# A change to a kernel

A Trainium2 kernel in raw Bass. Each change is traced through the code before it is run; then its result is given, and at the end why.

## The inputs

From the reference program:

~~~python
kernel_name = 'mk_decoder_postln_d1_seqx_r4_8b5b1a'
~~~

The reference program's inputs, by name, type and shape:

~~~text
x: float32 [16, 256, 256]
ctx_768: float32 [16, 256, 192]
L0_attn_mu_k: float32 [256]
L0_attn_mu_v: float32 [256]
L0_attn_mu_r: float32 [256]
L0_attn_Wk: float32 [256, 256]
L0_attn_Wv: float32 [256, 256]
L0_attn_Wr: float32 [256, 256]
L0_attn_W_out: float32 [256, 256]
L0_attn_w: float32 [256]
L0_attn_u: float32 [256]
L0_xattn_Wq: float32 [256, 256]
L0_xattn_bq: float32 [256]
L0_xattn_Wk: float32 [192, 256]
L0_xattn_bk: float32 [256]
L0_xattn_Wv: float32 [192, 256]
L0_xattn_bv: float32 [256]
L0_xattn_Wo: float32 [256, 256]
L0_xattn_bo: float32 [256]
L0_ffn_w_gate: float32 [16, 256]
L0_ffn_w1_e: float32 [16, 128, 256]
L0_ffn_w3_e: float32 [16, 128, 256]
L0_ffn_w2_e: float32 [16, 256, 128]
L0_ffn_w1_s: float32 [256, 256]
L0_ffn_w3_s: float32 [256, 256]
L0_ffn_w2_s: float32 [256, 256]
~~~

## The kernel

This version passes the check below. Parts that the changes do not touch are left out, as marked.

~~~python
from contextlib import ExitStack
import numpy as np
import concourse.bass as bass
from concourse import mybir
F32 = mybir.dt.float32
F32R = mybir.dt.float32r
ACT = mybir.ActivationFunctionType
ALU = mybir.AluOpType
AX = mybir.AxisListType
P = 128
L, TOK, D = 16, 256, 256
CKV = 192
CP = CKV // 2
NT = TOK // P
ND = D // P
HEADS, HD = 16, 16
HG = P // HD
E, F = 16, 128
GROUPS, TOPG, TOPK = 4, 2, 4
EG = E // GROUPS
BLK = E + 2
SCALE = float(HD) ** -0.5
CLAMP = 10000.0
EPS = 1e-5
HB = 2 * HD
QUAD = 4
RING = 6
PAIRS = L * HEADS // 2
class Event:
    def __init__(self, sem, per):
        self.sem, self.per = sem, per
    def at(self, l, k=None):
        return l * self.per + (self.per if k is None else k)
ROUTER_SIGNALS = [0, 6, 15, 17]
SELECTED = 14
PLANNED = 14
class Epoch:
    def __init__(self, k, first, steps, pair):
        self.k, self.first, self.steps, self.pair = k, first, steps, pair
        self.last = first + steps - 1
        self.blocks = NT * TOPK * steps + E
        self.pairs = self.blocks // 2
        self.cap = steps * TOK + P
        self.fill = steps * NT + 1
        self.dump = E * self.cap
EPOCHS = [Epoch(0, 0, 9, 0), Epoch(1, 9, 6, 44)]
DENSE = L - 1
ROUTED = sum(e.pairs for e in EPOCHS)
UNITS = ROUTED + E
EPOCH_OF = [e for e in EPOCHS for _ in range(e.steps)]
PAIR_EPOCH = [e for e in EPOCHS for _ in range(e.pairs)]
PLANS = {e.last + 2: e for e in EPOCHS}
# ... lines 53 to 60 stand in the diff
SPARE = DENSE * TOK * TOPK
LAST_T = {TAIL: 0, TAIL + 1: 1, TAIL + 2: 2, TAIL + 4: 3, TAIL + 5: 4, TAIL + 9: 5, TAIL + 10: 6, TAIL + 11: 8}
LAST_NORM = TAIL + 3
LAST_ROUTER = {TAIL + 6: 0, TAIL + 7: 1, TAIL + 8: 2}
LAST_COUNT, LAST_TURN, LAST_TABLES = TAIL + 1, TAIL + 5, TAIL + 6
LAST_PLAN = {TAIL + 2: 0, TAIL + 3: 1, TAIL + 4: 2}
FIRST = TAIL - START
LOADED = [START + EPOCHS[0].pairs + 6 + 7 * j // 4 for j in range(NT * EPOCHS[0].steps)]
LOADED += [START + ROUTED + 5 + j for j in range(NT * EPOCHS[1].steps)]
LOAD_AT = {u: j for j, u in enumerate(LOADED)}
COMBINED = [u + 2 for u in LOADED]
HALF_AT = {u: j for j, u in enumerate(COMBINED)}
WIDE = NT * EPOCHS[0].steps
WIDE_AT = {COMBINED[j] - 1: j for j in range(WIDE, NT * DENSE)}
RSQRT_AT = {COMBINED[NT * l + 1] + 2: l for l in range(DENSE)}
NORM_AT = {COMBINED[NT * (l + LATE)] + 1: l for l in range(DENSE - LATE)}
STORE_AT = {COMBINED[NT * (l + LATE)] + 2: l for l in range(DENSE - LATE)}
SUMMED = START + UNITS + 4
END = max(COMBINED[-1] + 2, SUMMED) + 1
VECS = ["mu_k", "mu_v", "mu_r", "w", "u", "bq", "bk"]
def decoder_layer(nc, x, xT, ctxT, vecs, rows, wproj, wctx, wo, w1, w3, w2, wg, ident, sel, sel2, picks, below, out):
    Xs = [nc.dram_tensor(f"Xs{e.k}", (e.dump + P, ROW), F32).ap() for e in EPOCHS]
    Yt = nc.dram_tensor("Yt", (SPARE, D), F32).ap()
    Base = nc.dram_tensor("Base", (L, P, NT, D), F32).ap()
    with ExitStack() as ctx:
        def sb(name, shape, dt=F32):
            return ctx.enter_context(nc.sbuf_tensor(name, shape, dt))
        def bank(name):
            return ctx.enter_context(nc.psum_tensor(name, [P, 512], F32))
        def sem(name):
            return ctx.enter_context(nc.semaphore(name))
        def event(name, per=1):
            return Event(sem(name), per)
        Wp = sb("Wp", [P, 5, ND, D])
        WK, WV, WR, WOUT, WQ = range(5)
        Wo = sb("Wo", [P, ND, D])
        Wc = sb("Wc", [CP, 2, 2, D])
        W13 = sb("W13", [P, ND, BLK, 2, F])
        W2 = sb("W2", [P, BLK, D])
        Wg = sb("Wg", [P, ND, E])
        idn = sb("idn", [P, P])
        selh = sb("selh", [HEADS, ND, P])
        lower = sb("lower", [P, E, E])
        ahead = sb("ahead", [P, P])
        heads_of = sb("heads_of", [P, P // HD])
        mask = sb("mask", [P, 2])
        ones = sb("ones", [P, P])
        numb = sb("numb", [P, 2 * E])
        index = sb("index", [P, 1])
        vec = sb("vec", [P, len(VECS), ND])
        bo_row = sb("bo_row", [P, D])
        decay = sb("decay", [P, ND])
# ... lines 113 to 121 left out
        cT = sb("cT", [CP, 2, 2, TOK])
# ... lines 123 to 154 left out
        dests = sb("dests", [P, IDS, 2], mybir.dt.uint32)
# ... lines 156 to 192 left out
        def score_banks(n):
            return four[:, 2:4] if n < QUADS and n % 2 else bS
# ... lines 195 to 215 left out
        s_ctx = [sem("s_ctx0"), sem("s_ctx1")]
# ... lines 217 to 237 left out
        d_z1 = event("d_z1")
# ... lines 239 to 244 left out
        p_k = event("p_k")
# ... lines 246 to 314 left out
        STEPS = range(-2, L)
        TAILS = range(TAIL, END)
        def gu_bank(i):
            return bT if i >= FIRST and i % 2 else bY
        def x_bank(i):
            return bM if i > FIRST and i % 2 else bC
        def late(i):
            return i + 1 >= FIRST
        def hid(i):
            return Sc[:, 0, 0, i % 2].rearrange("p (b f) -> p b f", b=2) if i >= FIRST else hidb[:, :, :]
# ... lines 325 to 328 left out
        def plan_bank(e):
            return bM if e.last + 3 < L else bO
        def slot_done(k):
            return p_slot.at(k - FIRST)
        @block.sync
        def _(sp):
# ... lines 335 to 343 left out
            def load_context(l):
                if l >= 2:
                    sp.wait_ge(p_v.sem, p_v.at(l - 2))
                sp.dma_start(cT[:, l % 2], ctxT[l].rearrange("(j p) t -> p j t", p=CP)).then_inc(s_ctx[l % 2], 16)
# ... lines 348 to 352 left out
            sp.dma_start(Wc[:, :, :, :], wctx.rearrange("w (j p) d -> p w j d", p=CP)).then_inc(s_att, 16)
# ... lines 354 to 411 left out
            def slot(s, g):
                a, b, t, u = s + 1, s + 2, s - 1, slot_of(s, g)
                i = u - START
# ... lines 415 to 418 left out
                if 0 <= a < L and 0 <= b < L and g == 4:
                    if s + 3 < L:
                        load_turned(s + 3)
                    load_context(b)
                if 0 <= a < L and 0 <= b < L and g == 5:
# ... lines 424 to 429 left out
                if 0 <= t < L and g == 7:
                    sp.wait_ge(d_acc.sem, d_acc.at(t))
                    sp.dma_start(Base[t], stg[:, :, :]).then_inc(s_base, 16)
            def tail(u):
                i = u - START
                if i == FIRST:
# ... lines 436 to 448 left out
            sp.dma_start(out[DENSE].rearrange("(t p) d -> p t d", p=P), stg[:, :, :]).then_inc(s_last, 16)
            for l in range(DENSE - LATE, DENSE):
                store(l)
            for p in range(OUTS):
                sp.wait_ge(s_out[p], 16 * ((DENSE + OUTS - 1 - p) // OUTS))
            sp.wait_ge(s_last, 16)
        @block.tensor
        def _(pe):
            mm = pe.matmul
            def proj(dst, w, src, n):
                for m in range(ND):
                    for j in range(n):
                        last = mm(dst[:, m, :], w[:, j, m * P:(m + 1) * P], src[:, j, :], start=(j == 0), stop=(j == n - 1))
                return last
            def token_proj(dst, w, src, n):
                for t in range(NT):
                    for j in range(n):
                        last = mm(dst[:, t, :], src[:, j, t * P:(t + 1) * P], w[:, j, :], start=(j == 0), stop=(j == n - 1))
                return last
            def turn(dst, src):
                for j in range(ND):
                    for t in range(NT):
                        last = pe.transpose(dst[:, j, t * P:(t + 1) * P], src[:, t, j * P:(j + 1) * P], idn[:, :])
                return last
            M, N = cols(bM), cols(bU)
            def first_part(s, n):
                if n == 0:
                    if s == 0:
                        pe.wait_ge(s_wk, 16)
                    else:
                        pe.wait_ge(a_q.sem, a_q.at(s - 1))
                    pe.wait_ge(g_mix.sem, g_mix.at(s, 1))
                    proj(M, Wp[:, WK], mix[:, 0], ND).then_inc(p_kvr.sem, 1)
                elif n == 1:
                    if s == 0:
                        pe.wait_ge(s_att, 32)
                    pe.wait_ge(g_mix.sem, g_mix.at(s, 2))
                    pe.wait_ge(a_ek.sem, a_ek.at(s))
                    proj(M, Wp[:, WV], mix[:, 1], ND).then_inc(p_kvr.sem, 1)
                elif n == 2:
                    pe.wait_ge(g_mix.sem, g_mix.at(s, 3))
                    pe.wait_ge(d_ekv.sem, d_ekv.at(s))
                    proj(M, Wp[:, WR], mix[:, 2], ND).then_inc(p_kvr.sem, 1)
            def context_v(s):
                if s >= 2:
                    pe.wait_ge(d_slots.sem, d_slots.at(s - 2))
                if s + 1 < L:
                    pe.wait_ge(a_thr.sem, a_thr.at(s + 1))
                if s in PLANS:
                    pe.wait_ge(d_plan.sem, d_plan.at(PLANS[s].k, 1))
                for t in range(NT):
                    for j in range(2):
                        last = mm(M[:, t, :], cT[:, s % 2, j, t * P:(t + 1) * P], Wc[:, 1, j, :], start=(j == 0), stop=(j == 1))
                last.then_inc(p_v.sem, 1)
            def project_out(s):
                if s:
# ... lines 505 to 517 stand in the diff
                pe.wait_ge(d_x1.sem, d_x1.at(s))
                pe.wait_ge(a_k.sem, a_k.at(s))
                if s - 1 in PLANS:
                    pe.wait_ge(d_rows.sem, d_rows.at(PLANS[s - 1].k))
                turn(M, x1).then_inc(p_x1T.sem, 1)
            def project_q(s):
                pe.wait_ge(a_x1T.sem, a_x1T.at(s))
                proj(M, Wp[:, WQ], x1T, ND).then_inc(p_q.sem, 1)
            def t_chunk(s, n):
                if n == 0:
                    if s:
                        pe.wait_ge(d_acc.sem, d_acc.at(s - 1))
                    pe.wait_ge(d_rr.sem, d_rr.at(s))
                    for t in range(NT):
                        last = pe.transpose(bU[0:HEADS, t * P:(t + 1) * P], rr[:, t], idn[:, :])
                    last.then_inc(p_rT.sem, 1)
                elif n == 1:
                    pe.wait_ge(a_rT.sem, a_rT.at(s))
                    pe.wait_ge(s_selh, 1)
                    for i in range(ND):
                        last = mm(N[:, i, :], selh[:, i, :], rT[:, :], start=True, stop=True)
                    last.then_inc(p_R.sem, 1)
                elif n == 2:
                    pe.wait_ge(d_ao.sem, d_ao.at(s))
                    if s == 0:
                        pe.wait_ge(s_wo, 16)
                    token_proj(N, Wo, ao, ND).then_inc(p_wo.sem, 1)
                elif n == 3:
                    pe.wait_ge(d_x2.sem, d_x2.at(s))
                    turn(N, x2[:, s % 2]).then_inc(p_x2T.sem, 1)
                elif n == 4:
                    pe.wait_ge(a_x2T.sem, a_x2T.at(s))
                    for t in range(NT):
                        for j in range(ND):
                            last = mm(bU[:, t * E:(t + 1) * E], x2T[:, j, t * P:(t + 1) * P], Wg[:, j, :], start=(j == 0), stop=(j == ND - 1))
                    last.then_inc(p_gate.sem, 1)
                elif n in (5, 6):
                    c = n - 5
                    if s == 0:
                        pe.wait_ge(s_ffn, 16 * 5)
                    if c:
                        pe.wait_ge(d_sh2.sem, d_sh2.at(s, 1))
                    else:
                        pe.wait_ge(a_gate.sem, a_gate.at(s))
                    for w in range(2):
                        for j in range(ND):
                            last = mm(N[:, w, :], W13[:, j, c, w, :], x2T[:, j, :], start=(j == 0), stop=(j == ND - 1))
                    last.then_inc(p_sg.sem, 1)
                elif n == 7:
                    if s == 0:
                        pe.wait_ge(s_small, 1)
                    if s + 3 < L:
                        pe.wait_ge(a_thr.sem, a_thr.at(s + 3))
                    elif s + 2 < L:
                        pe.wait_ge(a_q.sem, a_q.at(s + 2))
                    elif s + 1 < L:
# ... lines 574 to 578 left out
                    mm(bM[:, 0:E], ahead[:, :], picked[:, 0, :], start=True, stop=fresh)
                    if not fresh:
                        mm(bM[:, 0:E], ones[:, :], taken[:, s % 2, :], start=False, stop=True)
                    mm(bM[:, E:2 * E], ahead[:, :], picked[:, 1, :], start=True, stop=False)
                    last = mm(bM[:, E:2 * E], ones[:, :], picked[:, 0, :], start=False, stop=fresh)
                    if not fresh:
                        last = mm(bM[:, E:2 * E], ones[:, :], taken[:, s % 2, :], start=False, stop=True)
                    last.then_inc(p_pos.sem, 1)
                elif n == 8:
                    pe.wait_ge(d_sh2.sem, d_sh2.at(s, 2))
                    for t in range(NT):
                        for c in range(2):
                            last = mm(N[:, t, :], stg[:, c, t * P:(t + 1) * P], W2[:, c, :], start=(c == 0), stop=(c == 1))
                    last.then_inc(p_sy.sem, 1)
            def fold_bv():
# ... lines 594 to 600 left out
                for i in range(ND):
                    last = mm(N[:, 1, :], Sc[:, 1, 1, 0, i * P:(i + 1) * P], Wo[:, i, :], start=(i == 0), stop=(i == ND - 1))
                last.then_inc(p_bv.sem, 1)
            def count(e):
                pe.wait_ge(d_slots.sem, d_slots.at(e.last))
                if e.last + 3 < L:
                    pe.wait_ge(a_thr.sem, a_thr.at(e.last + 3))
                else:
                    pe.wait_ge(a_o.sem, a_o.at(L - 1))
                mm(plan_bank(e)[:, 0:E], ones[:, :], taken[:, (e.last + 1) % 2, :], start=True, stop=True).then_inc(p_cnt.sem, 1)
            def turn_plan(e):
                if e.last + 3 < L:
# ... lines 613 to 617 left out
            def score(n, m, t):
                s, g = divmod(n, HEADS // 2)
                r, j, odd = HB * (2 * (g % 2) + m), g // 4, g // 2 % 2
                return mm(cut(n)[:, m, t, :], QT[r:r + HB, s % 2, odd, j, t * P:(t + 1) * P], KT[r:r + HB, s % 2, j, :], start=True, stop=True)
            def scores(n):
                s, g = divmod(n, HEADS // 2)
                if n < QUADS and g % 2:
# ... lines 625 to 630 left out
                for t in range(NT):
                    for k in (n, n + 1) if n < QUADS else (n,):
                        for m in range(2):
                            last = score(k, m, t)
                last.then_inc(p_s.sem, 2 if n < QUADS else 1)
# ... lines 636 to 641 left out
            def values(q):
# ... lines 643 to 648 left out
                for k in range(NT):
                    for c in range(QUAD):
                        v = Vs[:, k, QUAD * i + c].rearrange("p b f -> p (b f)")[:, m * HD:m * HD + HB]
                        last = mm(cols(bO)[HB * c:HB * (c + 1), i, :], v, PT[:, (QUAD * q + c) % RING, k, :],
                                  start=(m == 0 and k == 0), stop=(m == 1 and k == NT - 1))
                last.then_inc(p_av.sem, 1)
            def turn_rows(i):
                pe.wait_ge(s_xb[i % XBUFS], 32 * (i // XBUFS + 1))
                if i == 0:
                    pe.wait_ge(d_clip.sem, d_clip.at(QUADS - 1))
                if i == FIRST + 1:
                    pe.wait_ge(a_v.sem, a_v.at(L - 1))
                    pe.wait_ge(d_slots.sem, d_slots.at(DENSE - 1))
                elif i > FIRST:
# ... lines 663 to 665 left out
                if 2 <= i <= FIRST:
# ... lines 667 to 671 left out
                if i <= FIRST:
                    last.then_inc(p_xb.sem, 1)
                return last
            def gate_up(i, w):
                if i < ROUTED:
                    pe.wait_ge(a_xb.sem, a_xb.at(i))
                if i == FIRST + 1:
                    pe.wait_ge(a_pt.sem, a_pt.at(2 * PAIRS - 1))
                elif i > FIRST:
# ... lines 681 to 683 left out
                for b in range(2):
                    for j in range(ND):
                        if i < ROUTED:
                            wj = W13[:, j].rearrange("p c n f -> p (c n f)")
                            last = mm(cols(gu_bank(i))[:, b, :], xbT[:, i % 2, j, b, :], wj[:, bass.ds(w[b], 2 * F)], start=(j == 0), stop=(j == ND - 1))
                        else:
                            wj = W13[:, j, 2 + i - ROUTED].rearrange("p n f -> p (n f)")
                            last = mm(cols(gu_bank(i))[:, b, :], x2T[:, j, b * P:(b + 1) * P], wj, start=(j == 0), stop=(j == ND - 1))
                if i < FIRST:
                    last.then_inc(p_gu.sem, 1)
                return last
            def turn_hidden(i):
                dst = bC
                pe.wait_ge(d_t2.sem, d_t2.at(i))
                if late(i):
                    dst = bS[:, 0]
                    if late(i - 1):
                        pe.wait_ge(a_h.sem, a_h.at(i - 1))
                    else:
                        pe.wait_ge(d_clip.sem, d_clip.at(PAIRS - 1))
                else:
                    if i:
                        pe.wait_ge(a_y.sem, a_y.at(i - 1))
                    if i + 1 < ROUTED:
                        pe.wait_ge(a_xb.sem, a_xb.at(i + 1))
                for b in range(2):
                    last = pe.transpose(dst[:, b * P:(b + 1) * P], hid(i)[:, b, :], idn[:, :])
                if not late(i):
                    last.then_inc(p_h.sem, 1)
                return last
            def down(i, w):
                pe.wait_ge(a_h.sem, a_h.at(i))
                w2f = W2[:, :, :].rearrange("p c d -> p (c d)")
                if i == ROUTED:
                    pe.wait_ge(d_cols.sem, d_cols.at(1))
                    pe.wait_ge(d_rows.sem, d_rows.at(1))
                    pe.wait_ge(d_acc.sem, d_acc.at(DENSE))
                if late(i - 1) and i < ROUTED:
                    pe.wait_ge(a_y.sem, a_y.at(i - 1))
                for b in range(2):
                    if i >= ROUTED:
                        last = mm((bO, bU)[b][:, 0:D], turned(i)[:, b, :], W2[:, 2 + i - ROUTED, :], start=(i == ROUTED), stop=(i == UNITS - 1))
                    elif late(i):
                        last = mm(bS[:, 1, b * D:(b + 1) * D], turned(i)[:, b, :], w2f[:, bass.ds(w[b], D)], start=True, stop=True)
                    else:
                        last = mm(cols(bC)[:, b, :], turned(i)[:, b, :], w2f[:, bass.ds(w[b], D)], start=True, stop=True)
                if not late(i):
                    last.then_inc(p_y.sem, 1)
                return last
            weights = {}
            def load_weights(i, b):
                if i < ROUTED:
                    if b == 0:
                        pe.wait_ge(d_rows.sem, d_rows.at(PAIR_EPOCH[i].k))
                    weights.setdefault(i, []).append(pe.value_load(w_of[0:1, 2 * i + b:2 * i + b + 1], min_val=2 * 2 * F, max_val=(BLK - 1) * 2 * F))
            def slot(s, g):
                n, a, b, t = 8 * s + g, s + 1, s + 2, s - 1
                i = slot_of(s, g) - START
# ... lines 742 to 747 stand in the diff
                    count(PLANS[s])
                if s == -1 and g == 0:
                    fold_bv()
                if T and g == 1:
                    t_chunk(t, 1)
# ... lines 753 to 763 stand in the diff
                    first_part(b, 2)
                if 0 <= i - 1 < ROUTED:
                    turn_hidden(i - 1)
                if 0 <= i < ROUTED:
                    if i == 0:
                        load_weights(0, 0)
                        load_weights(0, 1)
                    gate_up(i, weights[i])
                    load_weights(i + 1, 0)
                if 0 <= i - 1 < ROUTED:
                    down(i - 1, weights.pop(i - 1))
                if 0 <= i < ROUTED:
                    load_weights(i + 1, 1)
                if g % 2 == 0 and 0 <= n - 2 < PAIRS:
                    values(n // 2 - 1)
                if T and g == 0:
                    t_chunk(t, 0)
                if heads:
                    turn_probs(n, 1)
                if 0 <= s < L and g == 0:
                    context_v(s)
                if A and g == 1:
                    project_out(a)
                if T and g == 3:
                    t_chunk(t, 3)
                if s in PLANS and g == 3:
# ... lines 790 to 797 stand in the diff
                    t_chunk(t, 6)
                if T and g == 7:
                    t_chunk(t, 7)
                    t_chunk(t, 8)
                if 0 <= i + 1 < ROUTED:
                    turn_rows(i + 1)
            def tail(u):
                i = u - START
                if i == FIRST:
                    turn_rows(i + 1)
                if i < UNITS:
                    last = gate_up(i, weights.get(i))
                load_weights(i + 1, 0)
                if i + 2 < ROUTED:
                    last = turn_rows(i + 2)
                if late(i - 2) and i - 2 < UNITS:
                    last = turn_hidden(i - 2)
                if late(i - 4):
                    last = down(i - 4, weights.pop(i - 4, None))
                last.then_inc(p_slot.sem, 1)
                load_weights(i + 1, 1)
                if u == TAIL:
                    values(PAIRS // 2 - 1)
                if u in LAST_T:
                    t_chunk(DENSE, LAST_T[u])
                if u == LAST_COUNT:
                    count(EPOCHS[1])
                if u == LAST_TURN:
                    turn_plan(EPOCHS[1])
            pe.wait_ge(s_zero, 1)
            for s in STEPS:
                for g in range(8):
                    slot(s, g)
            for u in range(TAIL, SUMMED):
                tail(u)
        @block.scalar
        def _(act):
            fn = act.activation
            M = bM[:, :]
            def flat(t):
                return t.rearrange("p a b -> p (a b)")
            act.wait_ge(s_vec, 16)
            fn(ew[:, :], vec[:, 3, :], ACT.Exp).then_inc(s_ew, 1)
            fn(eu[:, :], vec[:, 4, :], ACT.Exp)
            act.wait_ge(s_ew, 1)
            fn(decay[:, :], ew[:, :], ACT.Exp, scale=-1.0).then_inc(s_decay, 1)
            act.wait_ge(s_qb, 1)
            def exp_k(s):
                act.wait_ge(p_kvr.sem, p_kvr.at(s, 1))
                if s:
                    act.wait_ge(g_state.sem, g_state.at(s - 1))
                fn(flat(ek), M, ACT.Exp).then_inc(a_ek.sem, 1)
            def tanh_r(s):
# ... lines 851 to 853 left out
                fn(flat(thr), M, ACT.Tanh, scale=0.5).then_inc(a_thr.sem, 1)
            def copy_k(s):
                act.wait_ge(p_k.sem, p_k.at(s))
# ... lines 857 to 861 left out
            def copy_v(s):
# ... lines 863 to 865 left out
                for t in range(NT):
                    v = M[:, t * D:(t + 1) * D].rearrange("p (i c m f) -> p i c m f", i=ND, m=2, c=QUAD)
# ... lines 868 to 871 left out
            def copy_x1(s):
                act.wait_ge(p_x1T.sem, p_x1T.at(s))
                fn(flat(x1T), M, ACT.Copy).then_inc(a_x1T.sem, 1)
# ... lines 875 to 900 left out
            def t_chunk(s, n):
                if n == 0:
                    act.wait_ge(p_rT.sem, p_rT.at(s))
                    fn(rT[:, :], bU[0:HEADS, 0:TOK], ACT.Copy).then_inc(a_rT.sem, 1)
                elif n == 3:
                    act.wait_ge(p_x2T.sem, p_x2T.at(s))
                    fn(flat(x2T[:, :, :]), bU[:, :], ACT.Copy).then_inc(a_x2T.sem, 1)
                elif n == 4:
                    act.wait_ge(p_gate.sem, p_gate.at(s))
                    fn(gth[:, :], bU[:, 0:NT * E], ACT.Tanh, scale=0.5).then_inc(a_gate.sem, 1)
                elif n in (5, 6):
                    c = n - 5
                    act.wait_ge(p_sg.sem, p_sg.at(s, c + 1))
                    if s:
                        act.wait_ge(s_base, 16 * s)
                    fn(stg[:, c, :], bU[:, 0:TOK], ACT.Tanh, scale=0.5).then_inc(a_stg.sem, 1)
            def copy_rows(i):
                if i > FIRST:
                    act.wait_ge(p_slot.sem, slot_done(max(i - 2, FIRST)))
# ... lines 920 to 923 left out
                if i == FIRST + 1:
# ... lines 925 to 928 left out
            def tanh_gate(i):
                if i >= FIRST:
# ... lines 931 to 946 left out
            def copy_y(i):
                if late(i):
                    act.wait_ge(p_slot.sem, slot_done(i + 4))
                    if not late(i - 1):
                        act.wait_ge(p_av.sem, p_av.at(4 * L - 1))
# ... lines 952 to 967 left out
            def slot(s, g):
                n, a, b, t = 8 * s + g, s + 1, s + 2, s - 1
                i = slot_of(s, g) - START
                heads, A, B, T = 0 <= n < PAIRS, 0 <= a < L, 0 <= b < L, 0 <= t < L
# ... lines 972 to 975 left out
                if A and g == 3:
                    copy_k(a)
                if A and g == 4:
                    copy_x1(a)
                if A and g == 5:
# ... lines 981 to 995 left out
                if T and g == 0:
                    copy_out(t)
                    t_chunk(t, 0)
                if 0 <= s < L and g == 0:
                    copy_v(s)
                if T and g == 3:
                    t_chunk(t, 3)
                if T and g == 4:
                    t_chunk(t, 4)
                if T and g == 5:
                    t_chunk(t, 5)
                if B and g == 5:
                    exp_k(b)
                if T and g == 6:
                    t_chunk(t, 6)
            def tail(u):
                i = u - START
                if i == FIRST:
                    copy_rows(i)
                else:
                    if i == FIRST + 1:
# ... lines 1017 to 1025 left out
                if u == TAIL:
                    copy_out(DENSE)
                if u in LAST_T:
                    t_chunk(DENSE, LAST_T[u])
# ... lines 1030 to 1036 left out
            for l in range(DENSE - LATE, DENSE):
                norm_out(l)
        @block.vector
        def _(dve):
            stt, tt, ts = dve.scalar_tensor_tensor, dve.tensor_tensor, dve.tensor_scalar
            M = cols(bM)
# ... lines 1043 to 1093 left out
            def weigh_k(s):
# ... lines 1095 to 1098 left out
                tt(ekv, ek, M, ALU.mult).then_inc(d_ekv.sem, 1)
# ... lines 1100 to 1103 left out
            def finish_wkv(s):
                dve.wait_ge(a_thr.sem, a_thr.at(s))
                dve.wait_ge(g_den.sem, g_den.at(s))
                stt(flat(num), flat(thr), 1.0, flat(num), ALU.add, ALU.mult).then_inc(d_num.sem, 1)
                dve.wait_ge(d_rden.sem, d_rden.at(s))
                dve.wait_ge(d_num.sem, d_num.at(s))
                tt(num, num, den, ALU.mult).then_inc(d_wkv.sem, 1)
            def add_x(s):
                dve.wait_ge(p_wout.sem, p_wout.at(s))
                dve.wait_ge(s_x, 16 * (s + 1))
                stt(x1[:, :, :], M, 0.5, x1[:, :, :], ALU.mult, ALU.add).then_inc(d_z1.sem, 1)
                dve.wait_ge(d_z1.sem, d_z1.at(s))
# ... lines 1116 to 1125 left out
            def t_chunk(s, n):
                if n == 0:
                    dve.wait_ge(a_exp.sem, a_exp.at(HEADS * (s + 1) - 1))
                    dve.reciprocal(rr[:, :, :], rs[:, s % 2]).then_inc(d_rr.sem, 1)
                elif n == 1:
                    dve.wait_ge(p_R.sem, p_R.at(s))
                    dve.wait_ge(a_o.sem, a_o.at(s))
                    tt(ao[:, :, :], ao[:, :, :], cols(bU), ALU.mult).then_inc(d_ao.sem, 1)
                elif n == 2:
                    dve.wait_ge(p_wo.sem, p_wo.at(s))
                    dve.wait_ge(g_x1b.sem, g_x1b.at(s))
                    if s >= 2:
                        dve.wait_ge(s_sent[s % 2], 16 * NT * TOPK * (s // 2))
                        dve.wait_ge(d_acc.sem, d_acc.at(s - 2))
                    tt(x2[:, s % 2, :, 0:D], x1b[:, s % 2], cols(bU), ALU.add).then_inc(d_z2.sem, 1)
            def router(s, part):
# ... lines 1142 to 1186 left out
                elif s == DENSE:
# ... lines 1188 to 1220 left out
            def hidden(i):
# ... lines 1222 to 1225 left out
                if i == FIRST:
                    dve.wait_ge(p_t.sem, p_t.at(2 * PAIRS - 1))
                elif i > FIRST:
# ... lines 1229 to 1240 left out
            def sum_dense():
                dve.wait_ge(p_slot.sem, slot_done(UNITS + 3))
                dve.wait_ge(d_acc.sem, d_acc.at(DENSE))
# ... lines 1244 to 1278 left out
                    after()
                    tt(bend[:, :], bfirst[:, 0:E], bnum[:, :], ALU.add)
                    did(ts(bshift[:, :], bfirst[:, :], -float(P), None, ALU.mult))
                    after()
                    did(stt(bshift[:, :], numb[:, 0:E + 1], float(e.cap), bshift[:, :], ALU.mult, ALU.add))
                    did(ts(bhot[:, 0:E], bend[:, :], index[:, 0:1], None, ALU.is_le))
                else:
                    after()
                    did(dve.tensor_reduce(bof[:, :], bhot[:, 0:E], AX.X, ALU.add))
                    after()
                    ts(bcol[:, 1:2], bof[:, :], float(E - 1), float(2 * F), ALU.min, ALU.mult)
                    did(ts(bhot[:, :], numb[:, 0:E + 1], bof[:, 0:1], None, ALU.is_equal))
                    after()
                    did(tt(bhot[:, :], bhot[:, :], bshift[:, :], ALU.mult))
                    after()
                    did(dve.tensor_reduce(bcol[:, 0:1], bhot[:, :], AX.X, ALU.add))
                    after()
                    did(stt(bcol[:, 0:1], index[:, :], float(P), bcol[:, 0:1], ALU.mult, ALU.add))
                    after()
                    did(ts(bcol[:, 1:2], bcol[:, 1:2], float(2 * 2 * F), None, ALU.add))
                    ts(bcol[:, 0:1], bcol[:, 0:1], float(e.dump), None, ALU.min).then_inc(d_cols.sem, 1)
                assert step[0] == PLAN_PARTS[part + 1]
            def tables(e):
                dve.wait_ge(p_cols.sem, p_cols.at(e.k))
                r = 2 * e.pair
                dve.tensor_copy(fetch_of[0:1, r:r + e.blocks], plan_bank(e)[0:1, 0:e.blocks])
                dve.tensor_copy(w_of[0:1, r:r + e.blocks], plan_bank(e)[0:1, P:P + e.blocks]).then_inc(d_rows.sem, 1)
            def combine(j):
                l, t = divmod(j, NT)
                total = acc[:, l % OUTS]
                if t == 0 and l >= OUTS:
                    dve.wait_ge(s_out[l % OUTS], 16 * (l // OUTS))
                y = yg[:, j % AHEAD]
                dve.wait_ge(s_yg[j % AHEAD], 32 * (j // AHEAD + 1))
                if j < WIDE:
                    tt(y[:, 0:2, :], y[:, 0:2, :], y[:, 2:4, :], ALU.add).then_inc(d_wide.sem, 1)
                    dve.wait_ge(d_wide.sem, d_wide.at(j))
                else:
                    dve.wait_ge(g_wide.sem, g_wide.at(j - WIDE))
                tt(y[:, 0, :], y[:, 0, :], y[:, 1, :], ALU.add).then_inc(d_two.sem, 1)
                dve.wait_ge(d_two.sem, d_two.at(j))
                tt(total[:, t, :], y[:, 0, :], y[:, TOPK, :], ALU.add).then_inc(d_sum.sem, 1)
                if t:
                    dve.wait_ge(d_sum.sem, d_sum.at(j))
                    moments(2 + l % 4, l // 4, total)
                elif l >= LATE:
                    finish(l - LATE)
            def finish(l):
                n = 2 + l % 4
                dve.wait_ge(g_rstd[n].sem, g_rstd[n].at(l // 4))
                stt(shift[:, l % 4, :], mv[:, n, :, 0], -1.0, rstd[:, n, :], ALU.mult, ALU.mult).then_inc(d_shift.sem, 1)
            def slot(s, g):
# ... lines 1331 to 1338 stand in the diff
                    norm(1, t, x2[:, t % 2, :, 0:D], x2[:, t % 2, :, 0:D], d_x2)
                if 0 <= n + 2 < PAIRS:
# ... lines 1341 to 1348 stand in the diff
                if T and g == 1:
                    t_chunk(t, 1)
                if T and g == 2:
                    t_chunk(t, 2)
                    dve.wait_ge(d_z2.sem, d_z2.at(t))
                    moments(1, t, x2[:, t % 2, :, 0:D])
                if A and g == 2:
                    norm(0, a, x1, x1, d_x1)
                if s in PLANS and g == 3:
                    tables(PLANS[s])
                if T and g == 6:
                    shared_hidden(t, 0)
                if T and g == 7:
                    shared_hidden(t, 1)
                if 0 <= i < ROUTED:
                    hidden(i)
                if T and g == 5:
                    router(t, 0)
                if T and g == 6:
                    router(t, 1)
                if B and g == 6:
                    weigh_k(b)
# ... lines 1371 to 1382 stand in the diff
                    t_chunk(DENSE, LAST_T[u])
                if u == LAST_NORM - 1:
                    dve.wait_ge(d_z2.sem, d_z2.at(DENSE))
                    moments(1, DENSE, x2[:, DENSE % 2, :, 0:D])
                if u == LAST_NORM:
                    norm(1, DENSE, x2[:, DENSE % 2, :, 0:D], x2[:, DENSE % 2, :, 0:D], d_x2)
                if u in LAST_PLAN:
                    plan(EPOCHS[1], LAST_PLAN[u])
                if u == LAST_TABLES:
                    tables(EPOCHS[1])
                if u in LAST_ROUTER:
                    router(DENSE, LAST_ROUTER[u])
                if u in LAST_T and LAST_T[u] in (5, 6):
                    shared_hidden(DENSE, LAST_T[u] - 5)
                if u in LAST_T and LAST_T[u] == 8:
                    shared_sum(DENSE)
                if u == SUMMED:
                    sum_dense()
                if u in HALF_AT:
                    combine(HALF_AT[u])
            for s in STEPS:
                for g in range(8):
                    slot(s, g)
            for u in TAILS:
                tail(u)
            norm(6, 0, stg, stg, d_last)
            for l in range(DENSE - LATE, DENSE):
                finish(l)
        @block.gpsimd
        def _(pool):
            def rsqrt(n, s):
                pool.wait_ge(d_vpe[n].sem, d_vpe[n].at(s))
                pool.tensor_tensor(rstd[:, n, :], vpe[:, n, :], mhalf[:, :], ALU.pow).then_inc(g_rstd[n].sem, 1)
            def final_rsqrt(l):
                rsqrt(2 + l % 4, l // 4)
            def mixes(s):
                pool.wait_ge(s_xT[s % 2], 16 * (s // 2 + 1))
                now, before = xTs[:, s % 2], xTs[:, 1 - s % 2]
                if s:
                    pool.wait_ge(p_kvr.sem, p_kvr.at(s - 1))
                pool.tensor_tensor(dx, now, before, ALU.subtract).then_inc(g_dx.sem, 1)
                pool.wait_ge(g_dx.sem, g_dx.at(s))
                for m in range(3):
                    mu = vec[:, m, :].rearrange("p (j a) -> p j a", a=1).to_broadcast([P, ND, TOK])
                    if m == 2:
                        pool.wait_ge(g_dmix.sem, g_dmix.at(s, 2))
                    pool.tensor_tensor(mix[:, m], dx, mu, ALU.mult).then_inc(g_dmix.sem, 1)
                    pool.wait_ge(g_dmix.sem, g_dmix.at(s, m + 1))
                    pool.tensor_tensor(mix[:, m], mix[:, m], before, ALU.add).then_inc(g_mix.sem, 1)
            def sums(s):
                pool.wait_ge(a_ek.sem, a_ek.at(s))
                pool.wait_ge(d_ekv.sem, d_ekv.at(s))
# ... lines 1435 to 1449 left out
            def send(s, part):
                if not 0 <= s < DENSE:
# ... lines 1452 to 1466 left out
                for t in range(NT):
                    q = t * TOPK + part
                    pool.indirect_dma_start(Xs[EPOCH_OF[s].k], bass.IndirectOffsetOnAxis(ap=slots[:, s % 2, q:q + 1], axis=0),
                                            x2[:, s % 2, t, :], None).then_inc(s_sent[s % 2], 16)
            def add_bo(s):
                if s == 0:
                    pool.wait_ge(d_bo.sem, 2)
                pool.wait_ge(d_x1.sem, d_x1.at(s))
                if s >= 2:
                    pool.wait_ge(d_z2.sem, d_z2.at(s - 2))
                for n in range(NT):
                    last = pool.tensor_tensor(x1b[:, s % 2, n, :], x1[:, n, :], bo_row[:, :], ALU.add)
                last.then_inc(g_x1b.sem, 1)
            def scatter(i):
                pool.wait_ge(a_y.sem, a_y.at(i))
                for b in range(2):
                    pool.indirect_dma_start(Yt, bass.IndirectOffsetOnAxis(ap=dests[:, i % IDS, b:b + 1], axis=0),
                                            y_rows(i)[:, b, :], None, bounds_check=SPARE - 1, oob_is_err=False).then_inc(s_yb[i % 4], 16)
            def step(s):
                a, b, t = s + 1, s + 2, s - 1
                A, B, T = 0 <= a < L, 0 <= b < L, 0 <= t < L
                def pairs(g):
                    if slot_of(s, g) - START - 2 >= 0:
                        scatter(slot_of(s, g) - START - 2)
                pairs(0)
                send(s - 2, 0)
                if B:
                    mixes(b)
                pairs(1)
                pairs(2)
                if A:
                    rsqrt(0, a)
                if T:
                    rsqrt(1, t)
                send(s - 2, 1)
                pairs(3)
                if A:
                    add_bo(a)
                pairs(4)
                if A and a + 1 < L:
                    state(a)
                send(s - 2, 2)
                pairs(5)
                send(s - 2, 3)
                pairs(6)
                if B:
                    sums(b)
                pairs(7)
            def wide(j):
                y = yg[:, j % AHEAD]
                pool.wait_ge(s_yg[j % AHEAD], 32 * (j // AHEAD + 1))
                pool.tensor_tensor(y[:, 0:2, :], y[:, 0:2, :], y[:, 2:4, :], ALU.add).then_inc(g_wide.sem, 1)
            def tail(u):
                i = u - START
                if i == FIRST:
                    scatter(i - 2)
                if late(i - 5) and i - 5 < ROUTED:
                    scatter(i - 5)
                if u in WIDE_AT:
                    wide(WIDE_AT[u])
                if u in RSQRT_AT:
                    final_rsqrt(RSQRT_AT[u])
                if u == LAST_NORM - 1:
                    rsqrt(1, DENSE)
                if 0 <= u - TAIL < TOPK:
                    send(DENSE - 1, u - TAIL)
            pool.iota(numb[:, :], [[1, 2 * E]], base=0, channel_multiplier=0, allow_small_or_imprecise_dtypes=True).then_inc(s_numb, 1)
            pool.iota(ahead[:, :], [[1, P]], base=0, channel_multiplier=-1, allow_small_or_imprecise_dtypes=True).then_inc(s_numb, 1)
            pool.iota(index[:, :], [[1, 1]], base=0, channel_multiplier=1, allow_small_or_imprecise_dtypes=True).then_inc(s_numb, 1)
            pool.wait_ge(s_zero, 1)
            pool.iota(blank[:, D:D + 1], [[1, 1]], base=SPARE, channel_multiplier=0, allow_small_or_imprecise_dtypes=True).then_inc(s_blank, 1)
            pool.wait_ge(s_vec, 16)
            pool.wait_ge(s_decay, 1)
            for s in STEPS:
                step(s)
            for u in TAILS:
                tail(u)
            rsqrt(6, 0)
def kernel(**inputs):
    import concourse.bacc as _bacc
    from concourse.bass_utils import run_bass_kernel_spmd as _run
    a = {k: np.asarray(v) for k, v in inputs.items()}
    at, xa, ff = "L0_attn_", "L0_xattn_", "L0_ffn_"
    def column(v):
        return v.reshape(ND, P).T
    p = np.arange(P)
    same = (p[:, None] // HD % 2 == p[None, :] // 64) & (p[:, None] % HD == p[None, :] % HD)
    block = p[None, :] // HD % 4
    picks = np.stack([same & (block % 2 == 0), same & (block % 2 == 1), same & (block < 2), same & (block >= 2)]).astype(np.float32)
    arrays = {
        "x": a["x"],
        "xT": a["x"].transpose(0, 2, 1),
        "ctxT": a["ctx_768"].transpose(0, 2, 1),
        "vecs": np.stack([column(a[at + "mu_k"]), column(a[at + "mu_v"]), column(a[at + "mu_r"]), column(a[at + "w"]),
                          column(a[at + "u"]), column(a[xa + "bq"]), column(a[xa + "bk"])], axis=1),
        "rows": np.stack([np.broadcast_to(a[xa + "bv"], (P, D)), np.broadcast_to(a[xa + "bo"], (P, D))]),
        "wproj": np.stack([a[at + "Wk"].T, a[at + "Wv"].T, a[at + "Wr"].T, a[at + "W_out"].T, a[xa + "Wq"]]),
        "wctx": np.stack([a[xa + "Wk"], a[xa + "Wv"]]),
        "wo": a[xa + "Wo"],
        "w1": np.concatenate([a[ff + "w1_s"], a[ff + "w1_e"].reshape(E * F, D)]).T,
        "w3": np.concatenate([a[ff + "w3_s"], a[ff + "w3_e"].reshape(E * F, D)]).T,
        "w2": np.concatenate([a[ff + "w2_s"].T.reshape(2, P, D), a[ff + "w2_e"].transpose(0, 2, 1)]),
        "wg": a[ff + "w_gate"].T,
        "ident": np.eye(P, dtype=np.float32),
        "sel": (np.arange(2 * HEADS)[:, None, None] % HEADS == HG * np.arange(ND)[None, :, None] + p[None, None, :] // HD).astype(np.float32),
        "sel2": np.concatenate([np.concatenate([np.eye(E), np.zeros((E, 1))], 1), np.concatenate([np.eye(E), np.ones((E, 1))], 1)]).astype(np.float32),
        "picks": picks,
        "below": np.ascontiguousarray(np.broadcast_to(np.tril(np.ones((E, E), np.float32), -1), (P, E, E))),
    }
# ... lines 1576 to 1580 left out
    out = nc.dram_tensor("out", (L, TOK, D), F32, kind="ExternalOutput").ap()
    decoder_layer(nc, *args, out)
    return _run(nc, [arrays], core_ids=[0]).results[0]["out"]
~~~

## The check

Each version is built for the chip and then run in the instruction-level simulator with its race detector on. The run must end, and the outputs must be finite and agree with the reference within bounds. A version can fail by a data race, a semaphore race, a deadlock, NaN or inf, wrong values, a read of memory that it has not written, or a refusal by the build. The simulator fills memory that was never written with NaN and refuses most reads of bytes that still belong to an earlier tile. The race detector takes semaphore waits and drains, with what follows from them, as order. Queue order serves between TensorE's matmuls and transposes, except in the row-tile case below; on another engine it does not order a compute instruction's write after an earlier compute instruction's read, whatever the distance. It also counts as data races, when nothing orders them, two engines on one PSUM bank and 32-partition quadrant, reads included; two matmuls from different row tiles of one tiling mode into one bank and quadrant; and two Pool instructions in which different Q7 cores both read or both write the same 16 partitions, the cores being counted from each operand's start partition. A wait on an engine's compute instruction covers its earlier compute instructions. Most reads of SBUF or PSUM bytes last written under another tensor's name are refused, padding included.

## Change 1, to the kernel above

~~~diff
--- before.py
+++ after.py
@@ -53,8 +53,8 @@
 PLAN_PARTS = [0, 3, 8, PLANNED]
 def slot_of(s, g):
     return 8 * (s + 2) + g
-START = slot_of(11, 6)
-QUADS = START - slot_of(0, 0)
+START = slot_of(15, 7)
+QUADS = (START - slot_of(0, 0)) // 2 * 2
 TAIL = slot_of(L, 0)
 AHEAD, LATE, OUTS, XBUFS, IDS = 3, 2, 4, 3, 12
 ROW = D + 16
@@ -505,13 +505,14 @@
                     pe.wait_ge(a_v.sem, a_v.at(s - 1))
                 pe.wait_ge(d_wkv.sem, d_wkv.at(s))
                 token_proj(M, Wp[:, WOUT], num, ND).then_inc(p_wout.sem, 1)
-            def context_k(s):
-                pe.wait_ge(s_ctx[s % 2], 16 * (s // 2 + 1))
-                pe.wait_ge(d_z1.sem, d_z1.at(s))
-                for m in range(ND):
-                    for j in range(2):
-                        last = mm(M[:, m, :], Wc[:, 0, j, m * P:(m + 1) * P], cT[:, s % 2, j, :], start=(j == 0), stop=(j == 1))
-                last.then_inc(p_k.sem, 1)
+            def context_k(s, m):
+                if m == 0:
+                    pe.wait_ge(s_ctx[s % 2], 16 * (s // 2 + 1))
+                    pe.wait_ge(d_z1.sem, d_z1.at(s))
+                for j in range(2):
+                    last = mm(M[:, m, :], Wc[:, 0, j, m * P:(m + 1) * P], cT[:, s % 2, j, :], start=(j == 0), stop=(j == 1))
+                if m == ND - 1:
+                    last.then_inc(p_k.sem, 1)
             def turn_x1(s):
                 if s == 0:
                     pe.wait_ge(s_const, 16 * 4)
@@ -742,6 +743,10 @@
                 heads, A, B, T = 0 <= n < PAIRS, 0 <= a < L, 0 <= b < L, 0 <= t < L
                 if 0 <= n + 2 < PAIRS:
                     scores(n + 2)
+                if A and g == 3:
+                    context_k(a, 0)
+                if A and g == 5:
+                    project_q(a)
                 if heads:
                     turn_probs(n, 0)
                 if s in PLANS and g == 0:
@@ -753,11 +758,11 @@
                 if T and g == 2:
                     t_chunk(t, 2)
                 if A and g == 3:
-                    context_k(a)
+                    context_k(a, 1)
                 if A and g == 4:
                     turn_x1(a)
-                if A and g == 5:
-                    project_q(a)
+                if T and g == 5:
+                    t_chunk(t, 5)
                 if B and g == 6:
                     first_part(b, 1)
                 if B and g == 7:
@@ -790,8 +795,6 @@
                     turn_plan(PLANS[s])
                 if T and g == 4:
                     t_chunk(t, 4)
-                if T and g == 5:
-                    t_chunk(t, 5)
                 if B and g == 5:
                     first_part(b, 0)
                 if T and g == 6:
@@ -1331,8 +1334,8 @@
                 n, a, b, t, u = 8 * s + g, s + 1, s + 2, s - 1, slot_of(s, g)
                 i = u - START
                 A, B, T = 0 <= a < L, 0 <= b < L, 0 <= t < L
-                if T and g == 0:
-                    t_chunk(t, 0)
+                if A and g == 0:
+                    finish_wkv(a)
                 if A and g == 2:
                     add_x(a)
                 if T and g == 3:
@@ -1341,8 +1344,6 @@
                     clip(n + 2)
                 if s == -1 and g == 0:
                     fold_bv()
-                if A and g == 0:
-                    finish_wkv(a)
                 if s in PLANS and g == 0:
                     for part in range(3):
                         plan(PLANS[s], part)
@@ -1371,12 +1372,12 @@
                 if T and g == 7:
                     router(t, 2)
                     shared_sum(t)
+                if 0 <= s < L and g == 7:
+                    t_chunk(s, 0)
                 if B and g == 7:
                     invert(b)
             def tail(u):
                 i = u - START
-                if u == TAIL:
-                    t_chunk(DENSE, 0)
                 if FIRST < i <= UNITS:
                     hidden(i - 1)
                 if u in LAST_T and LAST_T[u] in (1, 2):
~~~

### Trace

1. Hunks in order.
 - Constants: `START` and `QUADS`, and so `FIRST`, `LOADED`, `COMBINED` and every table keyed on them.
 - PE `context_k` is split by `m`, on bank `bM`, `cT`, `Wc`, semaphore `p_k`.
 - PE slot: `context_k(a, 0)` and `project_q(a)` go ahead of `turn_probs(n, 0)`. `context_k(a, 1)` takes the old place.
 - PE slot: `t_chunk(t, 5)` moves up (bank `bU`, `p_sg`).
 - DVE slot: `finish_wkv(a)` moves to the top (`num`, `den`).
 - DVE: `t_chunk(·, 0)` (`rr`, `d_rr`) goes from g=0 of the next step, or from the tail, to g=7 of its own step.

2. Numbers. `slot_of(s, g)` is 8(s+2)+g. The old `START` is 8·13+6=110 and `TAIL` is 8·18=144, so `FIRST` was 34 and `QUADS` 94. The new `START` is 8·17+7=143, so `FIRST=1` and `QUADS=(143-16)//2*2=126`. Epoch 0 has 88 blocks and 44 pairs, epoch 1 has 64 and 32, so `ROUTED=76` and `UNITS=92`. Only i=0 now runs in the main slots. `late(i)` is `i + 1 >= 1`, so late(0) is true and late(-1) is false.

3. Does an odd main-loop length break the score pairing? `QUADS=126` is even. Scores 124 and 125 are issued together at n=122, and 126 and 127 singly at n=124 and 125. `turn_rows(0)` runs on PE at u=142 and waits `d_clip.at(QUADS - 1)`, which is clip 125, issued on DVE in slot n=123 (u=139). That is earlier, so no cycle is seen there.

4. PE around the boundary. At u=143, i=0: weights 0 are loaded, then `gate_up(0)`, weights 1 and `turn_rows(1)`. The guard `0 <= i - 1` keeps `turn_hidden(-1)` and `down(-1)` out. At u=144, i=1: `turn_rows(2)`, `gate_up(1)`, `turn_rows(3)`. late(-1) and late(-3) are false. At u=145, `turn_hidden(0)` runs and takes the branch `d_clip.at(PAIRS - 1)`, since late(-1) is false. At u=147, `down(0)` runs. A middle trip, i=40, does `gate_up(40)`, `turn_rows(42)`, `turn_hidden(38)` and `down(36)`. At the last, i=95, `down(91)` runs. The PE side is consistent with `FIRST=1`.

5. DVE boundary. `hidden(0)` runs in the slot at i=0. In the tail, `FIRST < i <= UNITS` gives `hidden(1)` at i=2 through `hidden(91)` at i=92. No unit is missed or doubled.

6. Pool boundary. In `step`, `pairs(g)` asks for `slot_of(s, g) - START - 2 >= 0`. The greatest value is 143-143-2=-2, so no scatter is issued from the main loop. In `tail(144)`, i=1 equals `FIRST`, and

 `if i == FIRST: scatter(i - 2)`

 calls `scatter(-1)`. In the passing version this was `scatter(32)`, a real unit whose predecessors up to 31 came from `pairs`. The next line, `late(i - 5) and i - 5 < ROUTED`, first holds at i=5 and gives `scatter(0)`, and then each unit up to 75. So unit -1 is an extra, invented scatter.

7. Does a wait or guard stop `scatter(-1)`? `pool.wait_ge(a_y.sem, a_y.at(i))` with i=-1 is `-per + per`, which is 0, so the wait is met at once. No line in `scatter` tests the sign. It then issues two indirect DMAs with offsets `dests[:, -1 % 12, b:b+1]`, slot 11, and source `y_rows(-1)[:, b, :]`, and each adds to `s_yb[-1 % 4]`, index 3.

8. Who has written those bytes by then? The writer of `dests` is left out. By the `% IDS` index of the reader, slot 11 belongs to unit 11, whose scatter is issued at i=16, fifteen tail slots later. `y_rows` is also left out. If it picks buffers by `late`, unit -1 falls to the early ones, which no unit now fills, since every real unit is late. In any case no result of `down` exists yet: the first, `down(0)`, is at u=147, and Pool does not wait for it. An initial fill of either buffer on an unseen line cannot be excluded. Without one the DMA reads memory that was never written.

9. Further effects. `bounds_check=SPARE - 1, oob_is_err=False` would drop garbage offsets above 15·256·4-1=15359, but the offsets and source are still read. `s_yb[3]` also ends up ahead by two DMA increments, so a wait counted for unit 3 could be met by the wrong ones. The Trainium skill's page on DMA says that DMAs in flight on one semaphore can fill each other's count. That would be a race met later than the read.

10. Remaining hunks: `context_k`. m=0 writes `bM` columns 0–255 and m=1 the rest. The second `start` clears the bank's written bits, not data (the Trainium skill, PSUM), and group 0 is already complete. The wait on `d_z1` comes before m=0, and `p_k` rises only after m=1, which `copy_k` waits for. `turn_probs` lies between; its bank is left out. It holds as far as printed.

11. `project_q(a)` earlier at g=5 keeps its own wait `a_x1T.at(s)`, whose producer is ScalarE at g=4. `t_chunk(t, 5)` keeps `a_gate.at(s)`, so ScalarE's read of the gate logits in `bU` is finished before the new write.

12. `finish_wkv` keeps all four waits. `add_x` follows at g=2 as before.

13. `t_chunk(s, 0)` at slot (s, 7) overwrites `rr`. The reader of the earlier value is the PE transpose of step s-1. DVE has passed `t_chunk(s-1, 1)` in slot (s, 1), with its wait on `p_R.at(s-1)`, and PE issues that matmul after waiting `a_rT`, which follows `p_rT`. The overwrite is ordered. Step 15 is covered at slot (15, 7), so removing the call at `TAIL` drops nothing. Its wait on `a_exp` at 255 depends on ScalarE lines left out; clip 127 ran on DVE at n=125, ahead of it.

14. Weighing. The reorderings look sound. The certain fault is `scatter(-1)`: its wait is zero and nothing guards it, on any schedule. The first effect forecast is a read of unwritten `dests` or `y_rows` bytes. A data race on the same slots when unit 11 fills them, or through the early `s_yb[3]` counts, ranks second. Only initialised buffers on unseen lines could soften this.

Verdict before the run: it reads memory that it has not written, or goes out of bounds (chance of passing: 7 in 100).

### Result

The version read memory that it had not written, or went out of bounds.

~~~text
RuntimeError: Attempt to read data for sbuf tensor dests (id: 63) accessed memory that's uninitialized
~~~

## Trying a fix

Steps 6 to 8 found it: `scatter(-1)` reads unwritten `dests` slot 11. `START` sets it off. Its odd `FIRST` also keeps `turn_rows(2)` in `bC` before `a_xb.at(1)` is waited for. `slot_of(15, 6)` gives `FIRST=2`, mending both; guarding `scatter` alone would leave the bank conflict.

~~~diff
--- before.py
+++ after.py
@@ -54,5 +54,5 @@
 def slot_of(s, g):
     return 8 * (s + 2) + g
-START = slot_of(15, 7)
+START = slot_of(15, 6)
 QUADS = (START - slot_of(0, 0)) // 2 * 2
 TAIL = slot_of(L, 0)
~~~

`START` becomes 142, `QUADS` stays 126 and `FIRST` becomes 2. The tail then issues `scatter(0)`, a real early unit, and `late(i - 5)` continues from unit 1 at i=6. `x_bank` again takes `bM` at `FIRST + 1`, as with 34. The reordered PE and DVE calls stay, and their unseen neighbours could hide a second race or deadlock. The restored parity outweighs that risk. Chance of passing: 72 in 100.

The patched version passed the check.

The run confirms that the refused read is gone with `START` at 142; the patched version was not run on a chip. The patch cures the fault: `scatter(0)` replaces the invented call. It gives up one slot of the move, and unit 0 takes the early path again. The try states "the bank conflict" as certain, but lines 667 to 671 of `turn_rows` are left out and no run tested it. A guard on `scatter` alone, with `START` left at 143, was not tried either.

## Why change 1 failed

The check bans reading unwritten memory, and the hand-over line in the Pool tail is sound only while `FIRST` is at least 2. Before the change `FIRST` was 34, so `scatter(i - 2)` named unit 32, a real unit that followed those issued by `pairs`.

On a chip the code would still issue both DMAs. Any leftover offset up to 15359 would put a stray row into `Yt`, and `s_yb[3]` would gain 32 false counts. This is a real hazard, not run.

The trace in hindsight. The forecast was right, and steps 6 and 7 decided it. The close of step 4, that the PE side is consistent with `FIRST=1`, goes further than the printed lines. At an odd `FIRST` the bank parity shifts: `x_bank(1)` and `x_bank(2)` are both `bC`, and `gate_up(1)` takes `bT` although the wait on `a_pt` stands at `FIRST + 1`. No printed line settles whether these accesses are ordered; the failing run reported only the refused read, and the patched version has an even `FIRST`. Step 8 left open which buffer would be caught and whether an unseen fill existed; the message settles both for `dests`. Steps 3, 10 and 13 rested partly on left-out lines. The patched version keeps `QUADS` at 126 and those reorderings, so the check accepts them together. The surplus counts on `s_yb[3]` named in step 9 go with the invented call.

To carry over. When a change moves the boundary between a main loop and its tail, recompute every hand-over call such as `scatter(i - 2)` at the new first tail index. Check that its unit is not negative, because Python's modulo and a wait for 0 hide it. Check too whether the bank choices rely on the parity of the boundary.
